# Deferred low halves of v: raw copies parked by the Scalar engine, a separate bank-release rule for v items, and a thinner set of windows whose leading one-hots the Scalar engine makes

A Trainium2 kernel in raw Bass, reviewed for correctness before it was run.

## The reference

~~~python
import numpy as np
import jax
import jax.numpy as jnp
def _softmax(x, axis=-1):
    return jax.nn.softmax(x, axis=axis)
def _gelu(x):
    return jax.nn.gelu(x, approximate=True)
def _silu(x):
    return jax.nn.silu(x)
def _sigmoid(x):
    return jax.nn.sigmoid(x)
def _layernorm(x, axis=-1, eps=1e-05):
    m = jnp.mean(x, axis=axis, keepdims=True)
    v = jnp.var(x, axis=axis, keepdims=True)
    return (x - m) / jnp.sqrt(v + eps)
def _scatter_add(tgt, idx, src, axis=0):
    return tgt.at[idx].add(src)
def _segment_sum(src, seg, n):
    return jax.ops.segment_sum(src, seg, n)
kernel_name = 'mk_gnn_preln_d2_gnn_r8_71c7cb'
def setup_inputs(seed: int=0):
    np.random.seed(seed)
    _w = jnp.asarray
    def _rec_inputs():
        import jax
        import jax.numpy as jnp
        _gk = jax.random.key(seed)
        x = -0.0002928 + 1 * jax.random.normal(jax.random.fold_in(_gk, 1), (1024, 512), jnp.float32)
        src = jax.random.randint(jax.random.fold_in(_gk, 2), (16384,), 0, 1024, jnp.int32)
        dst = jnp.minimum((1024 * jax.random.uniform(jax.random.fold_in(_gk, 3), (16384,)) ** 2.0).astype(jnp.int32), 8191)
        _o = jnp.argsort(dst, stable=True)
        src = src[_o]
        dst = dst[_o]
        return (x, src, dst)
    x, src, dst = _rec_inputs()
    def _L0_gnn_setup():
        import jax, jax.numpy as jnp
        import numpy as np
        NEG = -1000000.0
        key = jax.random.key(seed)
        ks = jax.random.split(key, 8)
        N, D_IN, D_Q, D_K, E = (1024, 512, 512, 512, 32768)
        s = 1.0 / np.sqrt(D_IN)
        return {'x': jax.random.normal(ks[0], (N, D_IN), dtype=jnp.float32), 'edge_index': jax.random.randint(ks[1], (2, E), 0, N, dtype=jnp.int64), 'Wq': jax.random.normal(ks[2], (D_IN, D_Q), dtype=jnp.float32) * s, 'bq': jax.random.normal(ks[3], (D_Q,), dtype=jnp.float32) * 0.01, 'Wk': jax.random.normal(ks[4], (D_IN, D_K), dtype=jnp.float32) * s, 'bk': jax.random.normal(ks[5], (D_K,), dtype=jnp.float32) * 0.01, 'Wv': jax.random.normal(ks[6], (D_IN, D_K), dtype=jnp.float32) * s, 'bv': jax.random.normal(ks[7], (D_K,), dtype=jnp.float32) * 0.01}
    _L0_gnn_all = _L0_gnn_setup()
    _L0_gnn_in = {k: v for k, v in _L0_gnn_all.items() if k in ('Wq', 'bq', 'Wk', 'bk', 'Wv', 'bv')}
    del _L0_gnn_all
    def _L1_gnn_setup():
        import jax, jax.numpy as jnp
        import numpy as np
        N = 1250
        E = 20000
        IN_C = 512
        HID = 512
        OUT_C = 512
        BN_EPS = 1e-05
        key = jax.random.key(seed)
        ks = jax.random.split(key, 8)
        x = jax.random.normal(ks[0], (N, IN_C), dtype=jnp.float32)
        src = jax.random.randint(ks[1], (E,), 0, N)
        off = jax.random.randint(ks[2], (E,), 1, N)
        dst = (src + off) % N
        edge_index = jnp.stack([src, dst]).astype(jnp.int64)
        W1 = jax.random.normal(ks[3], (IN_C, HID), dtype=jnp.float32) * (1.0 / np.sqrt(IN_C))
        b1 = jnp.zeros((HID,), dtype=jnp.float32)
        gamma = jnp.ones((HID,), dtype=jnp.float32)
        beta = jnp.zeros((HID,), dtype=jnp.float32)
        W2 = jax.random.normal(ks[4], (HID, OUT_C), dtype=jnp.float32) * (1.0 / np.sqrt(HID))
        b2 = jnp.zeros((OUT_C,), dtype=jnp.float32)
        return {'x': x, 'W1': W1, 'b1': b1, 'gamma': gamma, 'beta': beta, 'W2': W2, 'b2': b2, 'edge_index': edge_index}
    _L1_gnn_all = _L1_gnn_setup()
    _L1_gnn_in = {k: v for k, v in _L1_gnn_all.items() if k in ('W1', 'b1', 'gamma', 'beta', 'W2', 'b2')}
    del _L1_gnn_all
    return {'x': x, 'src': src, 'dst': dst, 'L0_gnn_Wq': _L0_gnn_in['Wq'], 'L0_gnn_bq': _L0_gnn_in['bq'], 'L0_gnn_Wk': _L0_gnn_in['Wk'], 'L0_gnn_bk': _L0_gnn_in['bk'], 'L0_gnn_Wv': _L0_gnn_in['Wv'], 'L0_gnn_bv': _L0_gnn_in['bv'], 'L1_gnn_W1': _L1_gnn_in['W1'], 'L1_gnn_b1': _L1_gnn_in['b1'], 'L1_gnn_gamma': _L1_gnn_in['gamma'], 'L1_gnn_beta': _L1_gnn_in['beta'], 'L1_gnn_W2': _L1_gnn_in['W2'], 'L1_gnn_b2': _L1_gnn_in['b2']}
def reference(x, src, dst, L0_gnn_Wq, L0_gnn_bq, L0_gnn_Wk, L0_gnn_bk, L0_gnn_Wv, L0_gnn_bv, L1_gnn_W1, L1_gnn_b1, L1_gnn_gamma, L1_gnn_beta, L1_gnn_W2, L1_gnn_b2):
    import jax
    import jax.numpy as jnp
    def _L0_gnn_ref(x, edge_index, Wq, bq, Wk, bk, Wv, bv):
        import jax, jax.numpy as jnp
        import numpy as np
        NEG = -1000000.0
        q = x @ Wq + bq
        k = x @ Wk + bk
        v = x @ Wv + bv
        N = x.shape[0]
        adj = jnp.zeros((N, N), dtype=x.dtype).at[edge_index[0], edge_index[1]].set(1.0)
        a = q @ k.T / jnp.sqrt(jnp.asarray(q.shape[-1], dtype=x.dtype))
        a = a * adj + (1.0 - adj) * NEG
        attn = jax.nn.softmax(a, axis=-1)
        return attn @ v
    def _L1_gnn_ref(x, W1, b1, gamma, beta, W2, b2, edge_index):
        import jax, jax.numpy as jnp
        import numpy as np
        N = 1250
        E = 20000
        IN_C = 512
        HID = 512
        OUT_C = 512
        BN_EPS = 1e-05
        n = x.shape[0]
        loops = jnp.arange(n, dtype=edge_index.dtype)
        src = jnp.concatenate([edge_index[0], loops])
        dst = jnp.concatenate([edge_index[1], loops])
        deg = jax.ops.segment_sum(jnp.ones_like(dst, dtype=x.dtype), dst, num_segments=n)
        dinv = jnp.where(deg > 0, deg ** (-0.5), 0.0)
        w = dinv[src] * dinv[dst]
        def agg(h):
            return jax.ops.segment_sum(w[:, None] * h[dst], src, num_segments=n)
        h = x @ W1 + b1
        h = agg(h)
        mu = jnp.mean(h, axis=0)
        var = jnp.var(h, axis=0)
        h = gamma * (h - mu) * jax.lax.rsqrt(var + BN_EPS) + beta
        h = jax.nn.relu(h)
        h = h @ W2 + b2
        h = agg(h)
        return h
    edge_index = jnp.stack([src, dst])
    h = jnp.maximum(_layernorm(x, axis=-1), 0.0)
    x = x + _L0_gnn_ref(h, edge_index, L0_gnn_Wq, L0_gnn_bq, L0_gnn_Wk, L0_gnn_bk, L0_gnn_Wv, L0_gnn_bv)
    h = jnp.maximum(_layernorm(x, axis=-1), 0.0)
    x = x + _L1_gnn_ref(h, L1_gnn_W1, L1_gnn_b1, L1_gnn_gamma, L1_gnn_beta, L1_gnn_W2, L1_gnn_b2, edge_index)
    return x
_drawn_inputs = setup_inputs
def setup_inputs(seed=0):
    import zlib
    import numpy as np
    out = dict(_drawn_inputs(seed))
    spreads = {'L1_gnn_b1': (0.0, 0.1),
     'L1_gnn_gamma': (1.0, 0.2),
     'L1_gnn_beta': (0.0, 0.1),
     'L1_gnn_b2': (0.0, 0.1)}
    factors = {'L0_gnn_bq': 64.0, 'L0_gnn_bk': 64.0, 'L0_gnn_bv': 6.618}
    for name, (base, spread) in spreads.items():
        noise = np.random.default_rng([zlib.crc32(name.encode()), seed]).standard_normal(out[name].shape)
        drawn = base * np.exp(spread * noise) if base else spread * noise
        out[name] = jnp.asarray(drawn.astype(out[name].dtype))
    for name, factor in factors.items():
        out[name] = (out[name] * factor).astype(out[name].dtype)
    return out
~~~

## The kernel before

This version passed the check below.

Parts that the change does not touch are left out, as marked.

~~~python
from contextlib import ExitStack
import concourse.bass as bass
from concourse import mybir
P = 128
N = 1024
D = 512
E = 16384
NT = N // P
KC = D // P
NCH = E // P
HALF = 512
WIN = 64
NW = N // WIN
LEAD = 2
ACT_LEADS = 3
ACT_LAST = 10
UNROLL = 3
PAD = 4
ROUNDS = NW * (2 + NCH // UNROLL)
RING = 4
ORDER = (14, 15) + tuple(range(14))
ITEM_BANKS = 6
LOADS = 2
WARM = 26
XT = 4
ADJ = 2
P_UNIT = 32768.0
H_UNIT = 2048.0
EXACT = 4096.0
SCALE = float(D) ** -0.5
NEG = -1.0e6
EPS = 1e-5
ALU = mybir.AluOpType
ACT = mybir.ActivationFunctionType
AX = mybir.AxisListType
# ... lines 36 to 41 left out
def gnn_kernel(nc, x, src, dst, Wq, bq, Wk, bk, Wv, bv, W1, b1, gamma, beta, W2, b2, out):
    ctx = ExitStack()
    def sb(name, shape, dt, where=ctx):
        return where.enter_context(nc.sbuf_tensor(name, shape, dt))
    def shared(*groups):
        made = []
        for g in groups:
# ... lines 49 to 63 left out
    hold("region_qh", 32)
    WT, pT, h16, h16T, w_row, _, w2, _, hrow, _, w2_raw, g32 = shared(
        [("WT", [P, 2, 2, KC, D], F32R)],
        [("pT", [P, 2, NT, P], F32R), ("h16", [P, 2, D], F16), ("h16T", [P, 2, KC, P], F16), ("w_row", [P, D], F32),
         ("unused", [P, D], F32), ("w2", [P, 2, KC, D], F32R)],
        [("pT_place", [P, 2, 2, NT, P], F32R), ("hrow", [P, KC, D], F32)],
        [("pT_place2", [P, 2, 2, NT, P], F32R), ("w2_raw", [P, 2, KC, D], F32)],
        [("g32", [P, KC, N], F32)])
    hold("region_WT", 32)
    v, zT, edge_i, edge_f, chunk1, hit, reach = shared(
        [("v", [P, NT, 2, D], F32R)], [("zT", [P, 2, KC, N], F32R)],
        [("edge_i", [P, 2, P], I32), ("edge_f", [P, 2, P], F32), ("chunk1", [P, 2, NCH], F32),
         ("hit", [P, 2, NCH], F32), ("reach", [P, 2, NCH], F32)])
    hold("region_v", 32)
    T = sb("T", [P, 2, N], F32)
    cnt16 = sb("cnt16", [P, NT, NT, P], I16)
    adj, lead_oh = shared([("adj", [P, ADJ, N], I16)], [("lead_oh", [P, 2, LEAD, HALF], BF16)])
    hold("region_adj", 4)
    xt = sb("xt", [P, XT, D], F32)
# ... lines 83 to 126 left out
    ps = ctx.enter_context(nc.psum_tensor("ps", [P, 8, HALF], F32))
    bank = lambda b: ps[:, b, :]
    sem_names = """
    ident_zeroed ident_ready zeros_ready pad_ready iota_ready tables_ready consts
    dst_in src_in ext_ready ext_ps edge_f_ready ecol_ps ecol_ready drel_ready lim_ready lim_ps bounds_ready
    x_in0 x_in1 x_in2 x_in3 qk_bias_in bcol_in bias_in b1_in
    Wk_in0 Wk_in1 Wq_in0 Wq_in1 wB_in0 wB_in1 w2_in0 w2_in1 w_hi w_lo
    x_sums x_means x_squares ln_scale ln_coef h_ready item_ps item_hi item_lo uw_ready hw_second fill_ready
    ncol_ready lead_cols lead_dist lead_made onehots onehots_used c_done c16 loops_added adj_in0 adj_in1 adj_in2 adj_in3
    deg_ready degm_ready degm_ps flag_ready dinv_ready
    s_ps mask_set masked top_ready exp_done rinv_ready p16_hi p16_lo p16_hi_in p16_lo_in p_hi p_lo pv_ps xb_ready x1_ready
    bn_ready ln2_coef h2_ready h16_hi h16_lo h16_hi_in h16_lo_in h2T_hi h2T_lo w1_ps h1_tmp h1_hi h1_lo
    cnt_act cnt_dve bc_ps bc_ready agg1_ps g_ready g_stats z_coef z_ready z_hi z_lo
    w2_ps h2b_tmp h2b_hi h2b_lo agg2_ps out_ready out_done0 out_done1 out_done2 out_done3
    res_ready res_used pool_step dve_step
    """.split()
    S = {n: ctx.enter_context(nc.semaphore(n)) for n in sem_names}
    K, Q = 0, 1
    start = {("t", K, 0): 4, ("t", K, 1): 5, ("t", K, 2): 6, ("t", K, 3): 7, ("t", Q, 0): 2, ("t", Q, 1): 3,
             ("t", Q, 2): 4, ("t", Q, 3): 5, ("m", 0, 0): 6, ("m", 1, 0): 7, ("m", 2, 0): 2, ("m", 3, 0): 3,
             ("h", 0, 0): 4, ("h", 1, 0): 5, ("h", 2, 0): 6, ("h", 3, 0): 7}
    ahead = [[], [], [("v", 0, 0), ("v", 1, 0)], [("v", 2, 0), ("h", 4, 0)], [("v", 3, 0), ("h", 5, 0)],
             [("h", 6, 0), ("h", 7, 0)], [("v", 4, 0)], [("v", 5, 0)], [("v", 6, 0)], [("v", 7, 0)], [("q", 0, 0)],
             [("q", 0, 1)], [("q", 0, 2)], [("q", 0, 3)], [], [("w", 0, 0)]]
    final = {("q", 1, c): 4 + c for c in range(KC)}
    items = list(start) + sum(ahead, []) + list(final)
    nth = lambda item: items.index(item) + 1
    item_bank = lambda item: start.get(item, final.get(item, 2 + (items.index(item) - len(start)) % ITEM_BANKS))
    last_in = lambda b, end: max([n for n, other in enumerate(items[:end], 1) if item_bank(other) == b] + [0])
    drel = lambda i: (drel_first if i < NW // 2 else drel_second)[:, i % (NW // 2), :]
    row_of = lambda t: T[:, t // 2, t % 2 * D:(t % 2 + 1) * D] if t < KC else hrow[:, t - KC, :]
    def item_dest(item, part):
        what, n, c = item
        if what == "h":
            return hT[:, part, :, n * P:(n + 1) * P]
        if what == "t":
            return WT[:, n, part, :, c * P:(c + 1) * P]
        if what == "m":
            return M[:, part, n, :]
# ... lines 166 to 169 left out
        return v[:, n, part, :]
    def item_ps(item):
        ps_ = bank(item_bank(item))
        if item[0] in "ht":
# ... lines 174 to 176 left out
    w_hi_count = lambda i, j: i * LOADS + j + 1
    def weight_load(i, j, what):
        k = KC // LOADS
        w, raw = weights[i][1:3]
# ... lines 181 to 184 left out
    ACT_COUNTS, DVE_COUNTS = (0, 1, 2, 3), (4, 5, 6, 7)
    block = ctx.enter_context(nc.Block())
    @block.sync
    def _(sp):
        sp.dma_start(edge_i[:, 0, :], dst.rearrange("(c j) -> c j", j=P)).then_inc(S["dst_in"], 16)
        sp.dma_start(edge_i[:, 1, :], src.rearrange("(c j) -> c j", j=P)).then_inc(S["src_in"], 16)
        def load_x(n):
            if XT <= n < NT + XT:
                sp.wait_ge(S["h_ready"], n - XT + 1)
            if n >= NT + XT:
                sp.wait_ge(S["x1_ready"], n - NT - XT + 1)
            sp.dma_start(xt[:, n % XT, :], x[(n % NT) * P:(n % NT + 1) * P, :]).then_inc(S[f"x_in{n % XT}"], 16)
        def turn_counts(t):
            if t == 0:
                sp.wait_ge(S["c16"], 2 * NW)
            if t >= ADJ:
                sp.wait_ge(S["masked"], t - ADJ + 1)
# ... lines 202 to 221 left out
        for t in range(XT):
            load_x(NT + t)
        sp.wait_ge(S["item_ps"], nth(("v", NT - 1, 0)))
        load_w(1)
        sp.wait_ge(S["uw_ready"], 4)
        sp.dma_start(bias_row[:, 0, :], bv.rearrange("(o n) -> o n", o=1).to_broadcast([P, D])).then_inc(S["bias_in"], 16)
        sp.dma_start(bias_row[:, 1, :], b1.rearrange("(o n) -> o n", o=1).to_broadcast([P, D])).then_inc(S["b1_in"], 16)
# ... lines 229 to 261 left out
    def _(pool):
# ... lines 263 to 289 left out
        def ln1(t, last=True):
            p = slice(t, t + 2)
            pool.wait_ge(S["x_squares"], t + 2)
            step(pool.tensor_scalar(lnc[:, 1, p], xsum[:, 1, p], 1.0 / D, EPS, ALU.mult, ALU.add))
            if not last:
                pw(lnc[:, 2, p], lnc[:, 1, p], 2).then_inc(S["ln_scale"], 1)
                return
            step(pw(lnc[:, 2, p], lnc[:, 1, p], 2))
            pool.tensor_tensor(lnc[:, 3, p], lnc[:, 0, p], lnc[:, 2, p], ALU.mult).then_inc(S["ln_coef"], 2)
        def targets_of(i):
            pool.tensor_scalar(drel(i), dcol[:, :], float(-WIN * ORDER[i]), 0.0, ALU.add, ALU.add).then_inc(S["drel_ready"], 1)
        def lead_columns(i):
            bounds = pool.value_load(lohi[0:1, ORDER[i]:ORDER[i] + 1], min_val=256, max_val=257 * NCH)
            pool.tensor_copy(lead_col[:, i, :], ncol[:, bass.ds(bounds & (NCH - 1), LEAD)]).then_inc(S["lead_cols"], 1)
        pool.wait_ge(S["ecol_ready"], 2)
        pool.wait_ge(S["pad_ready"], 1)
# ... lines 306 to 311 left out
        ln1(4)
        ln1(6)
        pool.tensor_scalar(ncol[:, :], ecol[:, :], -1.0, 0.0, ALU.mult,
                           ALU.add).then_inc(S["ncol_ready"], 1)
        pool.wait_ge(S["ncol_ready"], 1)
        pool.wait_ge(S["bounds_ready"], 1)
        for i in range(ACT_LEADS, ACT_LAST):
            lead_columns(i)
        for i in range(8, NW):
            targets_of(i)
        pool.wait_ge(S["deg_ready"], 1)
        pw(dinv[:, :], deg[:, :], NT).then_inc(S["dinv_ready"], 1)
        def add_bv(t):
# ... lines 325 to 329 left out
        def ln2_coef(t):
            pool.wait_ge(S["bn_ready"], t + 1)
            step(pool.tensor_scalar(lnb[:, 0, t:t + 1], bnag[:, t, 1:2], 1.0, EPS, ALU.mult, ALU.add))
            step(pw(lnb[:, 1, t:t + 1], lnb[:, 0, t:t + 1], 1))
            pool.tensor_scalar(lnb[:, 2, t:t + 1], bnag[:, t, 0:1], lnb[:, 1, t:t + 1], -1.0, ALU.mult,
                               ALU.mult).then_inc(S["ln2_coef"], 1)
        for t in range(XT):
            add_bv(t)
        for t in range(NT):
            ln2_coef(t)
            if t + XT < NT:
                add_bv(t + XT)
        for c in range(KC):
# ... lines 343 to 349 left out
            pool.tensor_tensor(bnc[:, 3, c:c + 1], bcol[:, 1, c:c + 1], bnc[:, 0, c:c + 1],
                               ALU.subtract).then_inc(S["z_coef"], 1)
    @block.scalar
    def _(act):
        for j in range(LOADS):
            act.dma_start(half_of_qk(K, j), half_in_dram(Wk, j)).then_inc(S[f"Wk_in{j}"], 16)
        def split_w(i, loads=range(LOADS)):
            for j in loads:
                act.wait_ge(S[f"{weights[i][3]}{j}"], weights[i][4])
                act.activation(weight_load(i, j, "hi"), weight_load(i, j, "raw"),
                               ACT.Copy).then_inc(S["w_hi"], 1)
        def stats(t):
            if t == KC:
                act.wait_ge(S["item_ps"], nth(("m", KC - 1, 0)))
            for u in (t, t + 1):
                act.wait_ge(S[f"x_in{u % XT}"], 16 * (u // XT + 1))
                act.activation(row_of(u), xt[:, u % XT, :], ACT.Copy, accum_out=xsum[:, 0, u:u + 1]).then_inc(S["x_sums"], 1)
            act.wait_ge(S["x_sums"], t + 2)
            act.activation(lnc[:, 0, t:t + 2], xsum[:, 0, t:t + 2], ACT.Copy, scale=-1.0 / D).then_inc(S["x_means"], 2)
            act.wait_ge(S["x_means"], t + 2)
            for u in (t, t + 1):
                act.activation(row_of(u), xt[:, u % XT, :], ACT.Square, bias=lnc[:, 0, u:u + 1],
                               accum_out=xsum[:, 1, u:u + 1]).then_inc(S["x_squares"], 1)
        def layer_norm(t):
            act.wait_ge(S["ln_coef"], t + 1)
            act.activation(row_of(t), xt[:, t % XT, :], ACT.Relu,
                           bias=lnc[:, 3, t:t + 1], scale=lnc[:, 2, t:t + 1]).then_inc(S["h_ready"], 1)
        def counts(i):
            w = ORDER[i]
            rows = slice(w % 2 * WIN, (w % 2 + 1) * WIN)
            act.wait_ge(S["c_done"], i + 1)
            for a in range(2):
                act.activation(cnt16[rows, a * KC:(a + 1) * KC, w // 2, :],
                               ps[a * WIN:(a + 1) * WIN, i % 2, :].rearrange("p (s n) -> p s n", n=P), ACT.Copy,
                               accum_out=degp[rows, a, w // 2:w // 2 + 1]).then_inc(S["c16"], 1)
        def lead_onehots(i):
            n = i - ACT_LEADS + 1
            act.wait_ge(S["lead_cols"], n)
            for j in range(LEAD):
                act.activation(lead_oh[:, i % 2, j, :], iota[:, :], ACT.Abs,
                               bias=lead_col[:, i, j:j + 1]).then_inc(S["lead_dist"], 1)
            act.wait_ge(S["lead_dist"], LEAD * n)
            act.activation(lead_oh[:, i % 2, :, :], lead_oh[:, i % 2, :, :], ACT.Relu, bias=ones[:, 0:1],
                           scale=-1.0).then_inc(S["lead_made"], LEAD)
        def hi_of(item):
            what, n, c = item
            act.wait_ge(S["item_ps"], nth(item))
            if what == "q":
                if item == ("q", 0, 0):
                    act.wait_ge(S["uw_ready"], 4)
                if item == ("q", 1, 0):
                    act.wait_ge(S["c_done"], NW)
                act.activation(item_dest(item, 0), item_ps(item), ACT.Identity,
                               bias=uw[:, 0, c:c + 1]).then_inc(S["item_hi"], 1)
            else:
                act.activation(item_dest(item, 0), item_ps(item), ACT.Copy).then_inc(S["item_hi"], 1)
        def mask_fill(t):
            act.wait_ge(S["fill_ready"], t // KC + 1)
            if t >= 2:
                act.wait_ge(S["p16_lo"], t - 1)
            act.activation(T[:, t % 2, :], zerob[:, 0:1].to_broadcast([P, N]), ACT.Identity,
                           bias=fill[:, t:t + 1]).then_inc(S["mask_set"], 1)
        for item in list(start)[:8]:
            hi_of(item)
# ... lines 414 to 423 left out
        for i in range(NW):
            for item in ahead[i]:
                hi_of(item)
            if i == 2:
                for t in range(KC, NT):
                    layer_norm(t)
            if ACT_LEADS <= i + 1 < ACT_LAST:
                lead_onehots(i + 1)
            counts(i)
            if i == 1:
                stats(4)
                stats(6)
        hi_of(("q", 1, 0))
# ... lines 437 to 442 left out
        def p16_hi(t):
            act.wait_ge(S["exp_done"], t + 1)
            if t >= 1:
                act.wait_ge(S["p16_hi_in"], 16 * t)
            act.activation(p16[:, 0, :], T[:, t % 2, :], ACT.Copy, scale=P_UNIT).then_inc(S["p16_hi"], 1)
        def p_hi(t):
            act.wait_ge(S["p16_hi_in"], 16 * (t + 1))
            if t >= 1:
                act.wait_ge(S["pv_ps"], t)
            act.activation(pT[:, 0, :, :], p16T[:, 0, :, :], ACT.Copy, scale=1.0 / P_UNIT).then_inc(S["p_hi"], 1)
        def h2_relu(t):
            act.wait_ge(S["ln2_coef"], t + 1)
# ... lines 455 to 464 left out
        def h16_hi(t):
            act.wait_ge(S["h2_ready"], t + 1)
            if t >= 1:
                act.wait_ge(S["h16_hi_in"], 16 * t)
            act.activation(h16[:, 0, :], ht[:, :], ACT.Copy, scale=H_UNIT).then_inc(S["h16_hi"], 1)
        def h1_hi(t):
            act.wait_ge(S["h1_tmp"], t + 1)
            act.activation(qh[:, t, 0, :], vb[:, t % 2, :], ACT.Copy, scale=dinv[:, t:t + 1]).then_inc(S["h1_hi"], 1)
        def count_parts(blocks):
            for b in blocks:
                act.activation(cnt[:, b, :].rearrange("p (s n) -> p s n", n=P), cnt16[:, :, b, :], ACT.Copy).then_inc(S["cnt_act"], 1)
        act.wait_ge(S["dinv_ready"], 1)
        for i in range(NT + 3):
# ... lines 478 to 504 left out
            if i == NT + 1:
                act.wait_ge(S["bc_ps"], 1)
                act.activation(T[:, 1, :], ps[:, 4:6, :].rearrange("p a n -> p (a n)"),
                               ACT.Copy).then_inc(S["bc_ready"], 1)
            if i == NT:
                act.wait_ge(S["fill_ready"], 2)
                split_w(2)
            if i == NT - 1:
# ... lines 513 to 515 left out
        for c in range(KC):
# ... lines 517 to 519 left out
            act.wait_ge(S["z_ready"], c + 1)
            act.activation(zT[:, 0, c, :], g32[:, c, :], ACT.Copy).then_inc(S["z_hi"], 1)
        for t in range(NT):
            act.wait_ge(S["h2b_tmp"], t + 1)
            act.activation(qh[:, t, 0, :], vb[:, t % 2, :], ACT.Copy, scale=dinv[:, t:t + 1]).then_inc(S["h2b_hi"], 1)
    @block.vector
    def _(dve):
# ... lines 527 to 535 left out
        dve.tensor_reduce(ext[:, 0:1], edge_i[:, 0, :], AX.X, ALU.min)
        dve.tensor_reduce(ext[:, 1:2], edge_i[:, 0, :], AX.X, ALU.max).then_inc(S["ext_ready"], 1)
        dve.wait_ge(S["src_in"], 16)
        step(dve.tensor_scalar(edge_f[:, 1, :], edge_i[:, 1, :], float(HALF), float(N), ALU.is_ge, ALU.mult))
# ... lines 540 to 560 left out
        def split_w(i, j):
            dve.wait_ge(S["w_hi"], w_hi_count(i, j))
            dve.tensor_tensor(weight_load(i, j, "lo"), weight_load(i, j, "raw"),
                              weight_load(i, j, "hi").bitcast(F32), ALU.subtract).then_inc(S["w_lo"], 1)
        def lo_of(item):
            what, n, c = item
            dve.wait_ge(S["item_hi"], nth(item))
            hi = item_dest(item, 0).bitcast(F32)
            if what == "w":
                times_w_row(range(KC)).then_inc(S["item_lo"], 1)
            elif what == "q":
                dve.scalar_tensor_tensor(out=item_dest(item, 1), in0=item_ps(item),
                                         scalar=uw[:, 0, c:c + 1], in1=hi, op0=ALU.add,
                                         op1=ALU.subtract).then_inc(S["item_lo"], 1)
            else:
                dve.tensor_tensor(item_dest(item, 1), item_ps(item), hi, ALU.subtract).then_inc(S["item_lo"], 1)
        made = dve.alloc_register("made")
        dve.reg_mov(made, 0)
        dve.wait_ge(S["pad_ready"], 1)
        dve.wait_ge(S["iota_ready"], 1)
        dve.wait_ge(S["consts"], 1)
        def bounds_of(i):
            return dve.value_load(lohi[0:1, ORDER[i]:ORDER[i] + 1], min_val=256, max_val=257 * NCH)
        def chunks_of(i, c, count, src=True):
            k = dve.snap(made, min_val=0, max_val=ROUNDS)
            slot = k & (RING - 1)
# ... lines 587 to 592 left out
                              drel(i)[:, bass.ds(c, count)].rearrange("p (o u) -> p o u", o=1).to_broadcast(
                                  [P, P, count]), ALU.is_equal).then_inc(S["onehots"], 1)
            dve.reg_add(made, made, 1)
        def onehots(i, bounds):
            first, end = bounds & (NCH - 1), bounds >> 8
            dve.wait_ge(S["drel_ready"], i + 1)
            chunks_of(i, first, LEAD, not ACT_LEADS <= i < ACT_LAST)
            with dve.Fori(first + LEAD, end, UNROLL) as c:
                chunks_of(i, c, UNROLL)
        def columns_of_biases(n, ks):
            if (n, ks) == (K, (0, 1)):
                dve.wait_ge(S["qk_bias_in"], 32)
            for k in ks:
# ... lines 606 to 608 left out
            if (n, ks) == (Q, (2, 3)):
                ins = dve.scalar_tensor_tensor(out=bias_row[:, 0, :], in0=bias_row[:, 0, :], scalar=1.0,
                                               in1=bias_row[:, 1, :], op0=ALU.mult, op1=ALU.mult, accum_out=bqbk[:, 0:1])
            ins.then_inc(S["uw_ready"], 1)
        def times_w_row(blocks):
            for t in blocks:
                ins = dve.scalar_tensor_tensor(out=row_of(t), in0=row_of(t), scalar=1.0, in1=w_row[:, :], op0=ALU.mult,
                                               op1=ALU.mult, accum_out=hw[:, 0, t:t + 1])
            return ins
        def mask_level(blocks):
            if blocks.start == 0:
                dve.wait_ge(S["uw_ready"], 4)
                dve.wait_ge(S["item_lo"], nth(("w", 0, 0)))
            else:
                dve.wait_ge(S["hw_second"], 1)
            step(dve.tensor_scalar(hw[:, 1, blocks], hw[:, 0, blocks], bqbk[:, 0:1], -1.0, ALU.add, ALU.mult))
            dve.tensor_scalar(fill[:, blocks], hw[:, 1, blocks], NEG / SCALE, None, ALU.add).then_inc(S["fill_ready"], 1)
        early = list(start)
        for item in early[:2]:
# ... lines 628 to 635 left out
        dve.wait_ge(S["lim_ps"], 1)
        dve.tensor_scalar(lohi[0:1, :], bank(0)[0:1, 0:NW], float(NCH), None, ALU.add).then_inc(S["bounds_ready"], 1)
        dve.wait_ge(S["bounds_ready"], 1)
        bounds = bounds_of(0)
# ... lines 640 to 645 left out
        bounds = bounds_of(2)
        dve.wait_ge(S["ln_scale"], 1)
        dve.tensor_tensor(lnc[:, 3, 2:4], lnc[:, 0, 2:4], lnc[:, 2, 2:4], ALU.mult).then_inc(S["ln_coef"], 2)
        split_w(0, 1)
        for item in early[8:14]:
            lo_of(item)
        after = bounds_of(3)
        for item in early[14:]:
            lo_of(item)
        for i in range(2, NW):
            for item in ahead[i - 2]:
                lo_of(item)
            now = bounds
            bounds = after if i == 2 else bounds_of(i + 1) if i + 1 < NW else None
            onehots(i, now)
            if 6 <= i <= 9:
                columns_of_biases(K if i < 8 else Q, (0, 1) if i % 2 == 0 else (2, 3))
        for i in range(NW - 2, NW):
            for item in ahead[i]:
                lo_of(item)
        mask_level(slice(0, KC))
        dve.wait_ge(S["c16"], 2 * NW)
        step(dve.scalar_tensor_tensor(out=deg[:, :], in0=degp[:, 0, :], scalar=1.0, in1=degp[:, 1, :], op0=ALU.add,
                                      op1=ALU.add))
        dve.tensor_reduce(degm[:, 0:1], deg[:, :], AX.X, ALU.max).then_inc(S["degm_ready"], 1)
        dve.sem_inc(S["deg_ready"], 1)
        lo_of(("q", 1, 0))
        def large_flag():
            dve.wait_ge(S["degm_ps"], 1)
            step(dve.tensor_reduce(degm[0:1, 1:2], bank(6)[0:1, 0:P], AX.X, ALU.max))
            step(dve.tensor_scalar(degm[0:1, 2:3], degm[0:1, 1:2], EXACT, None, ALU.is_gt))
            dve.tensor_copy(flag[0:1, 0:1], degm[0:1, 2:3]).then_inc(S["flag_ready"], 1)
        def mask_and_max(t):
            dve.wait_ge(S["mask_set"], t + 1)
# ... lines 680 to 685 left out
            step(dve.tensor_reduce(smx[:, 0, t:t + 1], T[:, t % 2, :], AX.X, ALU.max))
            dve.tensor_scalar(smx[:, 1, t:t + 1], smx[:, 0, t:t + 1], -SCALE, None, ALU.mult).then_inc(S["top_ready"], 1)
        def p16_lo(t):
            dve.wait_ge(S["p16_hi"], t + 1)
            if t >= 1:
                dve.wait_ge(S["p16_lo_in"], 16 * t)
            dve.scalar_tensor_tensor(out=p16[:, 1, :], in0=T[:, t % 2, :], scalar=P_UNIT, in1=p16[:, 0, :], op0=ALU.mult,
                                     op1=ALU.subtract).then_inc(S["p16_lo"], 1)
            dve.wait_ge(S["exp_done"], t + 1)
            dve.reciprocal(smx[:, 3, t:t + 1], smx[:, 2, t:t + 1]).then_inc(S["rinv_ready"], 1)
        def p_lo(t):
            dve.wait_ge(S["p16_lo_in"], 16 * (t + 1))
            if t >= 1:
                dve.wait_ge(S["pv_ps"], t)
            dve.tensor_scalar(pT[:, 1, :, :], p16T[:, 1, :, :], 1.0 / P_UNIT, None, ALU.mult).then_inc(S["p_lo"], 1)
        def residual(t):
            n = NT + t
# ... lines 703 to 717 left out
        def h16_lo(t):
# ... lines 719 to 721 left out
            dve.scalar_tensor_tensor(out=h16[:, 1, :], in0=ht[:, :], scalar=H_UNIT, in1=h16[:, 0, :], op0=ALU.mult,
                                     op1=ALU.subtract).then_inc(S["h16_lo"], 1)
        def h1_tmp(t):
            dve.wait_ge(S["w1_ps"], t + 1)
            dve.tensor_tensor(vb[:, t % 2, :], bank(7), bias_row[:, 1, :], ALU.add).then_inc(S["h1_tmp"], 1)
        def h1_lo(t):
            dve.wait_ge(S["h1_hi"], t + 1)
            dve.scalar_tensor_tensor(out=qh[:, t, 1, :], in0=vb[:, t % 2, :], scalar=dinv[:, t:t + 1],
                                     in1=qh[:, t, 0, :].bitcast(F32), op0=ALU.mult,
                                     op1=ALU.subtract).then_inc(S["h1_lo"], 1)
        def count_parts(blocks):
            for b in blocks:
                dve.tensor_copy(cnt[:, b, :].rearrange("p (s n) -> p s n", n=P), cnt16[:, :, b, :]).then_inc(S["cnt_dve"], 1)
        dve.wait_ge(S["b1_in"], 16)
        for i in range(NT + 3):
# ... lines 737 to 753 left out
                split_w(2, 0)
                split_w(2, 1)
            if 3 <= i < NT:
                h1_lo(i - 3)
            if i == 0:
                large_flag()
                p16_lo(0)
                lo_of(("q", 1, 1))
                split_w(1, 0)
            if i == 1:
                p_lo(0)
                p16_lo(1)
                lo_of(("q", 1, 2))
# ... lines 767 to 769 left out
            if i == 2:
                times_w_row((6, 7)).then_inc(S["hw_second"], 1)
                mask_level(slice(KC, NT))
            if i == NT - 1:
# ... lines 774 to 781 left out
        def z_lo(c):
            dve.wait_ge(S["z_hi"], c + 1)
            dve.tensor_tensor(zT[:, 1, c, :], g32[:, c, :], zT[:, 0, c, :].bitcast(F32),
                              ALU.subtract).then_inc(S["z_lo"], 1)
        dve.wait_ge(S["flag_ready"], 1)
        large = dve.value_load(flag[0:1, 0:1], min_val=0, max_val=1)
        def rest_of_counts(g, cols, h_cols=None):
            with dve.If(large > 0):
                with dve.Fori(0, NT) as d:
# ... lines 791 to 795 left out
                    dve.tensor_tensor(res[:, 0:w].rearrange("p (s n) -> p s n", n=P),
                                      cnt16[:, cols.start // P:cols.stop // P, bass.ds(d, 1), :].rearrange(
                                          "p s t n -> p (s t) n"),
                                      cnt[:, bass.ds(d, 1), cols].rearrange("p t (s n) -> p (t s) n", n=P).bitcast(F32),
                                      ALU.subtract).then_inc(S["res_ready"], 1)
        dve.wait_ge(S["cnt_act"], len(ACT_COUNTS))
        dve.wait_ge(S["bc_ready"], 1)
        for c in range(KC):
# ... lines 804 to 817 left out
        for t in range(NT + 1):
# ... lines 819 to 823 left out
            if t >= 1:
                u = t - 1
                dve.wait_ge(S["h2b_hi"], u + 1)
                dve.scalar_tensor_tensor(out=qh[:, u, 1, :], in0=vb[:, u % 2, :], scalar=dinv[:, u:u + 1],
                                         in1=qh[:, u, 0, :].bitcast(F32), op0=ALU.mult,
                                         op1=ALU.subtract).then_inc(S["h2b_lo"], 1)
        for t in range(NT):
            rest_of_counts(2 * KC + t, slice(t * P, (t + 1) * P))
# ... lines 832 to 837 left out
    def _(pe):
        def three(out_, stat, mov, first, last):
            pe.matmul(out_, stat(1), mov(0), start=first, stop=False)
            pe.matmul(out_, stat(0), mov(1), start=False, stop=False)
# ... lines 842 to 850 left out
        pe.sem_inc(S["onehots_used"], RING)
        used = pe.alloc_register("used")
        pe.reg_mov(used, 0)
        def make(item):
            what, n, c = item
            i = nth(item)
            if last_in(item_bank(item), i - 1):
                pe.wait_ge(S["item_lo"], last_in(item_bank(item), i - 1))
            if what in "htw":
                if what == "h":
                    pe.wait_ge(S["h_ready"], n + 1)
                elif what == "t":
                    pe.wait_ge(S[f"{'Wk' if n == K else 'Wq'}_in{c // 2}"], 16)
                    if item_bank(item) == 3:
                        pe.wait_ge(S["ecol_ready"], 2)
                else:
                    pe.wait_ge(S["uw_ready"], 4)
                for k in range(KC):
                    at = slice(k * P, (k + 1) * P)
                    rows = (row_of(n)[:, at] if what == "h" else qk_raw[:, n, c, at] if what == "t" else
                            uw[:, 1, k:k + 1].to_broadcast([P, P]))
                    m = pe.transpose(bank(item_bank(item))[:, at], rows, ident[:, :])
                m.then_inc(S["item_ps"], 1)
                return
            if what == "m":
                pe.wait_ge(S["item_lo"], nth(("t", Q, n)))
            else:
                pe.wait_ge(S["item_lo"], nth(("h", n if what == "v" else 4 * n + 3, 0)))
            if item == ("v", 0, 0):
                pe.wait_ge(S["w_lo"], LOADS)
            if item == ("q", 1, 2):
                pe.wait_ge(S["flag_ready"], 1)
            for k in range(KC):
                if what == "v":
                    m = three(bank(item_bank(item)), lambda a: hT[:, a, k, n * P:(n + 1) * P],
                              lambda a: wB[:, a, k, :], k == 0, k == KC - 1)
                elif what == "m":
                    m = three(bank(item_bank(item)), lambda a: WT[:, Q, a, k, n * P:(n + 1) * P],
                              lambda a: WT[:, K, a, k, :], k == 0, k == KC - 1)
                else:
                    m = three(bank(item_bank(item)), lambda a: M[:, a, k, c * P:(c + 1) * P],
                              lambda a: hT[:, a, k, n * HALF:(n + 1) * HALF], k == 0, k == KC - 1)
            m.then_inc(S["item_ps"], 1)
        def bounds_of(i):
            return pe.value_load(lohi[0:1, ORDER[i]:ORDER[i] + 1], min_val=256, max_val=257 * NCH)
        def chunks(i, count, first):
            k = pe.snap(used, min_val=0, max_val=ROUNDS)
            slot = k & (RING - 1)
            pe.wait_ge(S["onehots"], k + 1)
            for j in range(count):
                m = pe.matmul(ps[:, i % 2, :], dst_oh[:, bass.ds(slot, 1), :, j].rearrange("p a n -> p (a n)"),
                              lead_oh[:, i % 2, j, :] if first and ACT_LEADS <= i < ACT_LAST else
                              src_oh[:, bass.ds(slot, 1), j, :].rearrange("p a n -> p (a n)"), start=first and j == 0,
                              stop=False, skip_group_check=True)
            m.then_inc(S["onehots_used"], 1)
            pe.reg_add(used, used, 1)
        def counts(i, bounds):
            if i >= 2:
                pe.wait_ge(S["c16"], 2 * (i - 1))
            if ACT_LEADS <= i < ACT_LAST:
                pe.wait_ge(S["lead_made"], LEAD * (i - ACT_LEADS + 1))
            first, end = bounds & (NCH - 1), bounds >> 8
            chunks(i, LEAD, True)
            with pe.Fori(first + LEAD, end, UNROLL):
                chunks(i, UNROLL, False)
            pe.matmul(ps[:, i % 2, 0:32], zerob[:, :], zerob[:, 0:32], start=False, stop=True,
                      skip_group_check=True).then_inc(S["c_done"], 1)
# ... lines 918 to 943 left out
                for item in early[12:]:
                    make(item)
        make(("q", 1, 0))
        def scores(t):
            if t == 0:
                pe.wait_ge(S["c16"], 2 * NW)
                pe.wait_ge(S["item_lo"], nth(("q", 0, KC - 1)))
            if t == 4:
                pe.wait_ge(S["item_lo"], len(items))
            if t >= 2:
                pe.wait_ge(S["masked"], t - 1)
            for n in range(2):
                for k in range(KC):
                    m = three(bank(2 * (t % 2) + n), lambda a: qh[:, t, a, k * P:(k + 1) * P],
                              lambda a: hT[:, a, k, n * HALF:(n + 1) * HALF], k == 0, k == KC - 1)
            m.then_inc(S["s_ps"], 1)
        def weighted_v(t):
            pe.wait_ge(S["p_hi"], t + 1)
            pe.wait_ge(S["p_lo"], t + 1)
            if t >= 1:
                pe.wait_ge(S["x1_ready"], t)
            for k in range(NT):
                m = three(bank(4), lambda a: pT[:, a, k, :], lambda a: v[:, k, a, :], k == 0, k == NT - 1)
            m.then_inc(S["pv_ps"], 1)
        def times_w1(t):
            pe.wait_ge(S["h2T_hi"], t + 1)
            pe.wait_ge(S["h2T_lo"], t + 1)
            if t == 0:
                pe.wait_ge(S["w_lo"], 2 * LOADS)
                pe.wait_ge(S["item_lo"], len(items))
            if t >= 1:
                pe.wait_ge(S["h1_tmp"], t)
            for k in range(KC):
                m = three(bank(7), lambda a: hnT[:, a, k * P:(k + 1) * P], lambda a: wB[:, a, k, :],
                          k == 0, k == KC - 1)
            m.then_inc(S["w1_ps"], 1)
# ... lines 980 to 985 left out
        def agg1(groups, ds):
            for g in groups:
                c, n = divmod(g, 2)
                for d in ds:
                    if g == 0:
                        pe.wait_ge(S["h1_lo"], d + 1)
                        if d in ACT_COUNTS:
                            pe.wait_ge(S["cnt_act"], ACT_COUNTS.index(d) + 1)
                        else:
                            pe.wait_ge(S["cnt_dve"], DVE_COUNTS.index(d) + 1)
                    for a in (1, 0):
                        last = d == NT - 1 and a == 0
# ... lines 998 to 1000 left out
                        m = pe.matmul(bank(g), qh[:, d, a, c * P:(c + 1) * P],
                                      cnt[:, d, n * HALF:(n + 1) * HALF], start=(d == 0 and a == 1), stop=last)
                if NT - 1 in ds:
                    m.then_inc(S["agg1_ps"], 1)
        for i in range(NT):
            scores(i)
            if i == 0:
                pe.wait_ge(S["degm_ready"], 1)
                pe.wait_ge(S["item_lo"], last_in(6, nth(("q", 1, 0))))
                pe.transpose(bank(6)[:, 0:P], degm[:, 0:1].to_broadcast([P, P]), ident[:, :]).then_inc(S["degm_ps"], 1)
                make(("q", 1, 1))
            if i == 1:
                make(("q", 1, 2))
                make(("q", 1, 3))
            if i >= 1:
# ... lines 1016 to 1081 left out
_INS = ["x", "src", "dst", "L0_gnn_Wq", "L0_gnn_bq", "L0_gnn_Wk", "L0_gnn_bk", "L0_gnn_Wv", "L0_gnn_bv",
        "L1_gnn_W1", "L1_gnn_b1", "L1_gnn_gamma", "L1_gnn_beta", "L1_gnn_W2", "L1_gnn_b2"]
def kernel(**inputs):
# ... lines 1085 to 1089 left out
    for name in _INS:
        a = np.ascontiguousarray(inputs[name])
        arrays[name + "_in"] = a
        args.append(nc.dram_tensor(name + "_in", a.shape, mybir.dt.from_np(a.dtype), kind="ExternalInput").ap())
    args.append(nc.dram_tensor("out_0", (N, D), F32, kind="ExternalOutput").ap())
# ... lines 1095 to 1098 left out
~~~

## The change

The Vector engine is the busy one during the sixteen count windows, so the subtraction giving the low half of each `v` block moves out of that loop. The Scalar engine copies the PSUM result twice, rounded into `v[:, n, 0, :]` and raw into the low half's place through the alias `v_raw`, and that second copy frees the bank. The Vector engine subtracts in place after the windows, before `weighted_v` needs the result. In exchange the Scalar engine makes leading one-hots for windows 3, 5, 7 and 9 only, the low half of `("q", 0, 3)` moves behind the loop, and the Pool engine's `add_bv` waits for the first six subtractions.

~~~diff
--- before.py
+++ after.py
@@ -11,10 +11,9 @@
 HALF = 512
 WIN = 64
 NW = N // WIN
 LEAD = 2
-ACT_LEADS = 3
-ACT_LAST = 10
+ACT_LEADS = (3, 5, 7, 9)
 UNROLL = 3
 PAD = 4
 ROUNDS = NW * (2 + NCH // UNROLL)
 RING = 4
@@ -69,10 +68,10 @@
         [("pT_place", [P, 2, 2, NT, P], F32R), ("hrow", [P, KC, D], F32)],
         [("pT_place2", [P, 2, 2, NT, P], F32R), ("w2_raw", [P, 2, KC, D], F32)],
         [("g32", [P, KC, N], F32)])
     hold("region_WT", 32)
-    v, zT, edge_i, edge_f, chunk1, hit, reach = shared(
-        [("v", [P, NT, 2, D], F32R)], [("zT", [P, 2, KC, N], F32R)],
+    v, v_raw, zT, edge_i, edge_f, chunk1, hit, reach = shared(
+        [("v", [P, NT, 2, D], F32R)], [("v_raw", [P, NT, 2, D], F32)], [("zT", [P, 2, KC, N], F32R)],
         [("edge_i", [P, 2, P], I32), ("edge_f", [P, 2, P], F32), ("chunk1", [P, 2, NCH], F32),
          ("hit", [P, 2, NCH], F32), ("reach", [P, 2, NCH], F32)])
     hold("region_v", 32)
     T = sb("T", [P, 2, N], F32)
@@ -130,9 +129,9 @@
     ident_zeroed ident_ready zeros_ready pad_ready iota_ready tables_ready consts
     dst_in src_in ext_ready ext_ps edge_f_ready ecol_ps ecol_ready drel_ready lim_ready lim_ps bounds_ready
     x_in0 x_in1 x_in2 x_in3 qk_bias_in bcol_in bias_in b1_in
     Wk_in0 Wk_in1 Wq_in0 Wq_in1 wB_in0 wB_in1 w2_in0 w2_in1 w_hi w_lo
-    x_sums x_means x_squares ln_scale ln_coef h_ready item_ps item_hi item_lo uw_ready hw_second fill_ready
+    x_sums x_means x_squares ln_scale ln_coef h_ready item_ps item_hi item_lo v_raw v_lo uw_ready hw_second fill_ready
     ncol_ready lead_cols lead_dist lead_made onehots onehots_used c_done c16 loops_added adj_in0 adj_in1 adj_in2 adj_in3
     deg_ready degm_ready degm_ps flag_ready dinv_ready
     s_ps mask_set masked top_ready exp_done rinv_ready p16_hi p16_lo p16_hi_in p16_lo_in p_hi p_lo pv_ps xb_ready x1_ready
     bn_ready ln2_coef h2_ready h16_hi h16_lo h16_hi_in h16_lo_in h2T_hi h2T_lo w1_ps h1_tmp h1_hi h1_lo
@@ -150,10 +149,18 @@
              [("q", 0, 1)], [("q", 0, 2)], [("q", 0, 3)], [], [("w", 0, 0)]]
     final = {("q", 1, c): 4 + c for c in range(KC)}
     items = list(start) + sum(ahead, []) + list(final)
     nth = lambda item: items.index(item) + 1
+    split_items = [item for item in items if item[0] != "v"]
+    nth_lo = lambda item: split_items.index(item) + 1
     item_bank = lambda item: start.get(item, final.get(item, 2 + (items.index(item) - len(start)) % ITEM_BANKS))
-    last_in = lambda b, end: max([n for n, other in enumerate(items[:end], 1) if item_bank(other) == b] + [0])
+    def left_bank(b, end):
+        before = [other for other in items[:end] if item_bank(other) == b]
+        if not before:
+            return None
+        if before[-1][0] == "v":
+            return S["v_raw"], before[-1][1] + 1
+        return S["item_lo"], nth_lo(before[-1])
     drel = lambda i: (drel_first if i < NW // 2 else drel_second)[:, i % (NW // 2), :]
     row_of = lambda t: T[:, t // 2, t % 2 * D:(t % 2 + 1) * D] if t < KC else hrow[:, t - KC, :]
     def item_dest(item, part):
         what, n, c = item
@@ -314,9 +321,9 @@
         pool.tensor_scalar(ncol[:, :], ecol[:, :], -1.0, 0.0, ALU.mult,
                            ALU.add).then_inc(S["ncol_ready"], 1)
         pool.wait_ge(S["ncol_ready"], 1)
         pool.wait_ge(S["bounds_ready"], 1)
-        for i in range(ACT_LEADS, ACT_LAST):
+        for i in ACT_LEADS:
             lead_columns(i)
         for i in range(8, NW):
             targets_of(i)
         pool.wait_ge(S["deg_ready"], 1)
@@ -332,8 +339,9 @@
             step(pool.tensor_scalar(lnb[:, 0, t:t + 1], bnag[:, t, 1:2], 1.0, EPS, ALU.mult, ALU.add))
             step(pw(lnb[:, 1, t:t + 1], lnb[:, 0, t:t + 1], 1))
             pool.tensor_scalar(lnb[:, 2, t:t + 1], bnag[:, t, 0:1], lnb[:, 1, t:t + 1], -1.0, ALU.mult,
                                ALU.mult).then_inc(S["ln2_coef"], 1)
+        pool.wait_ge(S["v_lo"], 6)
         for t in range(XT):
             add_bv(t)
         for t in range(NT):
             ln2_coef(t)
@@ -382,15 +390,15 @@
                 act.activation(cnt16[rows, a * KC:(a + 1) * KC, w // 2, :],
                                ps[a * WIN:(a + 1) * WIN, i % 2, :].rearrange("p (s n) -> p s n", n=P), ACT.Copy,
                                accum_out=degp[rows, a, w // 2:w // 2 + 1]).then_inc(S["c16"], 1)
         def lead_onehots(i):
-            n = i - ACT_LEADS + 1
+            n = ACT_LEADS.index(i) + 1
             act.wait_ge(S["lead_cols"], n)
             for j in range(LEAD):
-                act.activation(lead_oh[:, i % 2, j, :], iota[:, :], ACT.Abs,
+                act.activation(lead_oh[:, n % 2, j, :], iota[:, :], ACT.Abs,
                                bias=lead_col[:, i, j:j + 1]).then_inc(S["lead_dist"], 1)
             act.wait_ge(S["lead_dist"], LEAD * n)
-            act.activation(lead_oh[:, i % 2, :, :], lead_oh[:, i % 2, :, :], ACT.Relu, bias=ones[:, 0:1],
+            act.activation(lead_oh[:, n % 2, :, :], lead_oh[:, n % 2, :, :], ACT.Relu, bias=ones[:, 0:1],
                            scale=-1.0).then_inc(S["lead_made"], LEAD)
         def hi_of(item):
             what, n, c = item
             act.wait_ge(S["item_ps"], nth(item))
@@ -402,8 +410,10 @@
                 act.activation(item_dest(item, 0), item_ps(item), ACT.Identity,
                                bias=uw[:, 0, c:c + 1]).then_inc(S["item_hi"], 1)
             else:
                 act.activation(item_dest(item, 0), item_ps(item), ACT.Copy).then_inc(S["item_hi"], 1)
+            if what == "v":
+                act.activation(v_raw[:, n, 1, :], item_ps(item), ACT.Copy).then_inc(S["v_raw"], 1)
         def mask_fill(t):
             act.wait_ge(S["fill_ready"], t // KC + 1)
             if t >= 2:
                 act.wait_ge(S["p16_lo"], t - 1)
@@ -426,9 +436,9 @@
                 hi_of(item)
             if i == 2:
                 for t in range(KC, NT):
                     layer_norm(t)
-            if ACT_LEADS <= i + 1 < ACT_LAST:
+            if i + 1 in ACT_LEADS:
                 lead_onehots(i + 1)
             counts(i)
             if i == 1:
                 stats(4)
@@ -563,8 +573,10 @@
             dve.tensor_tensor(weight_load(i, j, "lo"), weight_load(i, j, "raw"),
                               weight_load(i, j, "hi").bitcast(F32), ALU.subtract).then_inc(S["w_lo"], 1)
         def lo_of(item):
             what, n, c = item
+            if what == "v":
+                return
             dve.wait_ge(S["item_hi"], nth(item))
             hi = item_dest(item, 0).bitcast(F32)
             if what == "w":
                 times_w_row(range(KC)).then_inc(S["item_lo"], 1)
@@ -573,8 +585,14 @@
                                          scalar=uw[:, 0, c:c + 1], in1=hi, op0=ALU.add,
                                          op1=ALU.subtract).then_inc(S["item_lo"], 1)
             else:
                 dve.tensor_tensor(item_dest(item, 1), item_ps(item), hi, ALU.subtract).then_inc(S["item_lo"], 1)
+        def v_lo(blocks):
+            for n in blocks:
+                dve.wait_ge(S["item_hi"], nth(("v", n, 0)))
+                dve.wait_ge(S["v_raw"], n + 1)
+                dve.tensor_tensor(v[:, n, 1, :], v_raw[:, n, 1, :], v[:, n, 0, :].bitcast(F32),
+                                  ALU.subtract).then_inc(S["v_lo"], 1)
         made = dve.alloc_register("made")
         dve.reg_mov(made, 0)
         dve.wait_ge(S["pad_ready"], 1)
         dve.wait_ge(S["iota_ready"], 1)
@@ -595,9 +613,9 @@
             dve.reg_add(made, made, 1)
         def onehots(i, bounds):
             first, end = bounds & (NCH - 1), bounds >> 8
             dve.wait_ge(S["drel_ready"], i + 1)
-            chunks_of(i, first, LEAD, not ACT_LEADS <= i < ACT_LAST)
+            chunks_of(i, first, LEAD, i not in ACT_LEADS)
             with dve.Fori(first + LEAD, end, UNROLL) as c:
                 chunks_of(i, c, UNROLL)
         def columns_of_biases(n, ks):
             if (n, ks) == (K, (0, 1)):
@@ -617,9 +635,9 @@
             return ins
         def mask_level(blocks):
             if blocks.start == 0:
                 dve.wait_ge(S["uw_ready"], 4)
-                dve.wait_ge(S["item_lo"], nth(("w", 0, 0)))
+                dve.wait_ge(S["item_lo"], nth_lo(("w", 0, 0)))
             else:
                 dve.wait_ge(S["hw_second"], 1)
             step(dve.tensor_scalar(hw[:, 1, blocks], hw[:, 0, blocks], bqbk[:, 0:1], -1.0, ALU.add, ALU.mult))
             dve.tensor_scalar(fill[:, blocks], hw[:, 1, blocks], NEG / SCALE, None, ALU.add).then_inc(S["fill_ready"], 1)
@@ -652,16 +670,16 @@
         after = bounds_of(3)
         for item in early[14:]:
             lo_of(item)
         for i in range(2, NW):
-            for item in ahead[i - 2]:
+            for item in ahead[i - 2] if i < NW - 1 else []:
                 lo_of(item)
             now = bounds
             bounds = after if i == 2 else bounds_of(i + 1) if i + 1 < NW else None
             onehots(i, now)
             if 6 <= i <= 9:
                 columns_of_biases(K if i < 8 else Q, (0, 1) if i % 2 == 0 else (2, 3))
-        for i in range(NW - 2, NW):
+        for i in range(NW - 3, NW):
             for item in ahead[i]:
                 lo_of(item)
         mask_level(slice(0, KC))
         dve.wait_ge(S["c16"], 2 * NW)
@@ -669,8 +687,9 @@
                                       op1=ALU.add))
         dve.tensor_reduce(degm[:, 0:1], deg[:, :], AX.X, ALU.max).then_inc(S["degm_ready"], 1)
         dve.sem_inc(S["deg_ready"], 1)
         lo_of(("q", 1, 0))
+        v_lo(range(0, 6))
         def large_flag():
             dve.wait_ge(S["degm_ps"], 1)
             step(dve.tensor_reduce(degm[0:1, 1:2], bank(6)[0:1, 0:P], AX.X, ALU.max))
             step(dve.tensor_scalar(degm[0:1, 2:3], degm[0:1, 1:2], EXACT, None, ALU.is_gt))
@@ -756,8 +775,9 @@
             if 3 <= i < NT:
                 h1_lo(i - 3)
             if i == 0:
                 large_flag()
+                v_lo(range(6, NT))
                 p16_lo(0)
                 lo_of(("q", 1, 1))
                 split_w(1, 0)
             if i == 1:
@@ -853,10 +873,11 @@
         pe.reg_mov(used, 0)
         def make(item):
             what, n, c = item
             i = nth(item)
-            if last_in(item_bank(item), i - 1):
-                pe.wait_ge(S["item_lo"], last_in(item_bank(item), i - 1))
+            left = left_bank(item_bank(item), i - 1)
+            if left:
+                pe.wait_ge(*left)
             if what in "htw":
                 if what == "h":
                     pe.wait_ge(S["h_ready"], n + 1)
                 elif what == "t":
@@ -872,11 +893,11 @@
                     m = pe.transpose(bank(item_bank(item))[:, at], rows, ident[:, :])
                 m.then_inc(S["item_ps"], 1)
                 return
             if what == "m":
-                pe.wait_ge(S["item_lo"], nth(("t", Q, n)))
+                pe.wait_ge(S["item_lo"], nth_lo(("t", Q, n)))
             else:
-                pe.wait_ge(S["item_lo"], nth(("h", n if what == "v" else 4 * n + 3, 0)))
+                pe.wait_ge(S["item_lo"], nth_lo(("h", n if what == "v" else 4 * n + 3, 0)))
             if item == ("v", 0, 0):
                 pe.wait_ge(S["w_lo"], LOADS)
             if item == ("q", 1, 2):
                 pe.wait_ge(S["flag_ready"], 1)
@@ -898,18 +919,18 @@
             slot = k & (RING - 1)
             pe.wait_ge(S["onehots"], k + 1)
             for j in range(count):
                 m = pe.matmul(ps[:, i % 2, :], dst_oh[:, bass.ds(slot, 1), :, j].rearrange("p a n -> p (a n)"),
-                              lead_oh[:, i % 2, j, :] if first and ACT_LEADS <= i < ACT_LAST else
+                              lead_oh[:, (ACT_LEADS.index(i) + 1) % 2, j, :] if first and i in ACT_LEADS else
                               src_oh[:, bass.ds(slot, 1), j, :].rearrange("p a n -> p (a n)"), start=first and j == 0,
                               stop=False, skip_group_check=True)
             m.then_inc(S["onehots_used"], 1)
             pe.reg_add(used, used, 1)
         def counts(i, bounds):
             if i >= 2:
                 pe.wait_ge(S["c16"], 2 * (i - 1))
-            if ACT_LEADS <= i < ACT_LAST:
-                pe.wait_ge(S["lead_made"], LEAD * (i - ACT_LEADS + 1))
+            if i in ACT_LEADS:
+                pe.wait_ge(S["lead_made"], LEAD * (ACT_LEADS.index(i) + 1))
             first, end = bounds & (NCH - 1), bounds >> 8
             chunks(i, LEAD, True)
             with pe.Fori(first + LEAD, end, UNROLL):
                 chunks(i, UNROLL, False)
@@ -946,11 +967,11 @@
         make(("q", 1, 0))
         def scores(t):
             if t == 0:
                 pe.wait_ge(S["c16"], 2 * NW)
-                pe.wait_ge(S["item_lo"], nth(("q", 0, KC - 1)))
+                pe.wait_ge(S["item_lo"], nth_lo(("q", 0, KC - 1)))
             if t == 4:
-                pe.wait_ge(S["item_lo"], len(items))
+                pe.wait_ge(S["item_lo"], len(split_items))
             if t >= 2:
                 pe.wait_ge(S["masked"], t - 1)
             for n in range(2):
                 for k in range(KC):
@@ -959,8 +980,10 @@
             m.then_inc(S["s_ps"], 1)
         def weighted_v(t):
             pe.wait_ge(S["p_hi"], t + 1)
             pe.wait_ge(S["p_lo"], t + 1)
+            if t == 0:
+                pe.wait_ge(S["v_lo"], NT)
             if t >= 1:
                 pe.wait_ge(S["x1_ready"], t)
             for k in range(NT):
                 m = three(bank(4), lambda a: pT[:, a, k, :], lambda a: v[:, k, a, :], k == 0, k == NT - 1)
@@ -969,9 +992,9 @@
             pe.wait_ge(S["h2T_hi"], t + 1)
             pe.wait_ge(S["h2T_lo"], t + 1)
             if t == 0:
                 pe.wait_ge(S["w_lo"], 2 * LOADS)
-                pe.wait_ge(S["item_lo"], len(items))
+                pe.wait_ge(S["item_lo"], len(split_items))
             if t >= 1:
                 pe.wait_ge(S["h1_tmp"], t)
             for k in range(KC):
                 m = three(bank(7), lambda a: hnT[:, a, k * P:(k + 1) * P], lambda a: wB[:, a, k, :],
@@ -1005,9 +1028,9 @@
         for i in range(NT):
             scores(i)
             if i == 0:
                 pe.wait_ge(S["degm_ready"], 1)
-                pe.wait_ge(S["item_lo"], last_in(6, nth(("q", 1, 0))))
+                pe.wait_ge(*left_bank(6, nth(("q", 1, 0))))
                 pe.transpose(bank(6)[:, 0:P], degm[:, 0:1].to_broadcast([P, P]), ident[:, :]).then_inc(S["degm_ps"], 1)
                 make(("q", 1, 1))
             if i == 1:
                 make(("q", 1, 2))
~~~

## The check

The check is the build for the chip, then a run in the instruction-level simulator with its race detector on. The run must end, and the outputs must be finite and agree with the reference within bounds. The ways it can end:

A. it passes
B. a data race: two accesses to the same memory (SBUF, PSUM or DRAM) that nothing orders, a PSUM bank conflict among them
C. a semaphore race: a wait that different increments can meet, or an increment or clear that is not ordered with a wait and can change what the wait sees
D. deadlock or hang: instructions wait on each other for ever, whether the build finds the cycle, the simulator stops, or the run times out
E. NaN or inf turns up in an output or on the way
F. wrong values: finite, but they differ from the reference by more than the check allows
G. a read of memory that was never written or still holds another tile's data, or an access out of bounds
H. the build refuses the kernel: no space, an operand or instruction that the hardware rules do not allow, or a check of the builder such as low-precision accumulation
I. the chip stops the program with an error

## The review, before the run

**Renumbering of `item_lo`.** There are 37 items, 8 of them v, so `split_items` has 29. The Vector engine's order is the 16 starts, then h4..h7 (17–20), q00..q03 (21–24), w (25) and q10..q13 (26–29). This matches `nth_lo`. The loop handles `ahead[0..12]` (`if i < NW - 1 else []`) and the tail `range(NW - 3, NW)` handles 13, 14 and 15, so nothing is skipped or repeated. `scores(4)` and `times_w1(0)` wait for 29, which is reached. `item_hi` and `item_ps` still count every item, and their waits keep `nth`.

**Bank release.** `left_bank` gives:
- h6 (bank 2): `v_raw` 1; h7 (3): `v_raw` 2; v4 (4): `v_raw` 3; v6 (6): `v_raw` 4.
- q02 (4): `v_raw` 5; q03 (5): `v_raw` 6; w (6): `v_raw` 7; q13 (7): `v_raw` 8.
- v5 (5): `item_lo` 17; v7 (7): 18; q00: 19; q01: 20; q10 (4): 23; q11 (5): 24; q12 (6): 25.

The Scalar engine emits v blocks in order 0..7, so count n+1 names block n. Its rounded copy precedes the raw copy in the same FIFO, so `v_raw` covers both PSUM reads. The kernel already relies on such in-order completion (`ext[:, 0:1]` is signalled by the increment for `ext[:, 1:2]`). The degree transpose waits on `left_bank(6, 34)`, which is w at 25, as before.

**The new writer of region_v.** This place deserves the least trust. If the group is packed in order, `v[:, 0, 1, :]` is bytes 2048–4095, where `chunk1` and `hit` lie. The Vector engine used to overwrite them; now the Scalar engine does, earlier. Its write waits for `item_ps` 17. The v0 matmul behind that waits for `nth_lo(("h", 0, 0))` = 13, which the Vector engine increments after it has passed `dve.wait_ge(S["lim_ps"], 1)`. Edge setup and the PE's limit read are therefore ordered first.

**`v_lo`.** It waits for `item_hi` and `v_raw` n+1, and reads and writes the same elements in place at equal offsets, as `times_w_row` already does. The output dtype is F32R and the raw alias is F32 of identical shape, 32 KiB, equal to `hold("region_v", 32)`. `weighted_v(0)` waits for `v_lo` 8; that implies the high halves too. `zT` still comes after the weighted sums.

**Deadlock.**
- Pool waits for `v_lo` 6 only after issuing `dinv_ready`. The Vector engine reaches 6 after `lo_of(("q", 1, 0))`, needing only the count windows, `uw_ready` and earlier work, nothing from `add_bv`.
- Blocks 6 and 7 follow `large_flag`, which needs `degm_ps`. The PE issues that after `scores(0)`, needing `item_lo` 24 and 25, both already issued.
- Delaying q03 blocks nobody inside the loop: w needs `v_raw` 7 and q10 needs 23.

**Leading one-hots.** Windows 3, 5, 7, 9 give n = 1..4 and slots 1, 0, 1, 0; the PE uses `(ACT_LEADS.index(i) + 1) % 2`, the same slots. Window 7's write to slot 1 is issued after `counts(5)`, hence after `c_done` 6, when window 3 is finished. Window 9 follows `c_done` 8, past window 5. Pool increments `lead_cols` four times in the same order, and `lead_made` reaches 2n. Windows 4, 6, 8 now get source one-hots through the same ring and `onehots_used` guard as windows 0–2.

**Build.** About 121 semaphores are used, of the 256 on the core, of which some are reserved. A semaphore and a tensor share the name `v_raw`; they are different kinds of object. Hidden lines could still name `ACT_LAST` or `last_in` (the size of `lead_col`, for instance) or hold an old `item_lo` count; every visible use was converted.

**Numerics.** Raw minus rounded is the same fp32 subtraction from the same PSUM value. The one-hots are exact.

Chances: A 89%, B 4%, C 1%, D 2%, E 0.5%, F 1%, G 0.5%, H 1.5%, I 0.5%.

Forecast: A

## The result

The version passed the check. It also gave the right result on a Trainium2 chip.

## Why

**Two counters replace one, and every wait was renumbered.** `items` has 37 entries, 8 of them v. `lo_of` now returns at once for v, so `item_lo` ends at 29. All visible waits on it use `nth_lo(...)`, `len(split_items)` or `left_bank`.

One wait left as `len(items)` would have hung. In `scores(4)` the PE would wait for 37, while the Vector engine's increments stop at 29. A leftover `nth` of an item behind the first v, with a reachable value, would wait for too late an item; it would hang too where the PE makes that item only later, as v7 waiting for 24, the low half of q03, would. The Vector engine's order still matches `split_items`: the loop takes `ahead[0]` to `ahead[12]`, and `range(NW - 3, NW)` takes 13, 14 and 15.

**Bank release.** `return S["v_raw"], before[-1][1] + 1` is right because the v blocks stand in `items` in the order 0 to 7, and `hi_of` increments `v_raw` once per block in that order.
- h6 (bank 2) waits for `v_raw` 1 and h7 (bank 3) for 2.
- v4 waits for 3, v6 for 4, q02 for 5, q03 for 6, w for 7 and `("q", 1, 3)` for 8.

Both PSUM reads of a v block are on the Scalar engine, and the raw copy is second. The Trainium skill's page "PSUM — Partial Sum Buffer" calls that engine's queue strict FIFO. Releasing the bank on the first copy's increment would have let the PE write the bank during the second. The page says such an overlap is not arbitrated.

**The low half in place.** `v_lo` waits for `item_hi` and for `v_raw` n+1, then reads `v_raw[:, n, 1, :]` and writes the same bytes as `v[:, n, 1, :]`. Input and output have the same shape and offsets.

The F32 alias matters. Raw data written through the F32R view would be treated as a rounded half, as `v[:, n, 0, :]` is, and the subtraction would lose its remainder. How F32R rounds is taken from the split scheme in the code; a version without the alias was not run.

**Consumer of the low half.** `item_lo` no longer counts the v items, so `weighted_v` has `pe.wait_ge(S["v_lo"], NT)`. The visible Vector order also puts `v_lo(range(6, NT))` in trip i = 0, ahead of `p_lo(0)` in trip i = 1, and the PE already waits for `p_lo`. Moving `v_lo` behind `p_lo(0)` would have left the new wait as the only guard.

**Earlier overwrite of the edge scratch.** The Scalar engine now writes `v[:, 0, 1, :]`, probably over `chunk1` and `hit`. The chain is:
- the write waits for `item_ps` 17;
- the v0 matmul behind that waits for `item_lo` 13;
- the Vector engine issues increment 13 in `early[8:14]`, after `dve.wait_ge(S["lim_ps"], 1)`.

The layout made by `shared` is inferred, since its body is left out.

**Leading one-hots.** The Scalar engine writes slot `n % 2` with n = 1 to 4 for windows 3, 5, 7 and 9. The PE reads `(ACT_LEADS.index(i) + 1) % 2`, the same slots 1, 0, 1, 0. Had one side kept `i % 2`, they would have disagreed at windows 5 and 9, because all four windows are odd.

**No cycle.** In Pool's order, `dinv_ready` comes before `pool.wait_ge(S["v_lo"], 6)`. In the Vector engine's order, `deg_ready` comes before `v_lo(range(0, 6))`. Nothing visible between those two needs `add_bv`. Blocks 6 and 7 follow `large_flag`, whose `degm_ps` the PE issues after `scores(0)`; that needs `item_lo` 24 and 25, both issued earlier.

**Not settled.** No run leaves out a single wait, so which ones are strictly needed is not run. No timing is shown, so whether the change is faster is open. The body of `add_bv` is left out, so whether Pool's new wait orders data cannot be told.

## On a chip

The check counts a PSUM bank conflict that nothing orders as a data race, and none was reported. The Trainium skill's page "PSUM — Partial Sum Buffer" says that two engines meeting on one bank and quadrant raise an error, and that colliding reads mostly return wrong data. The chip run shown gave the right result, so this did not show there. The time that `v_lo`, with two SBUF inputs, may cost beside Pool work is not shown by any run.

## The review in hindsight

The forecast of A was right. The deciding step was the renumbering: "There are 37 items, 8 of them v, so `split_items` has 29", followed by a value for each later bank hand-over and a check that the Vector engine emits in that order. It closed both the hang and the early-release suspicion.

It named the new writer of region_v as the place of least trust and closed it with the chain from `item_ps` 17 through `item_lo` 13 to `lim_ps`, with the packing stated as a condition.

There is one small gap. The list under "Bank release" starts at h6 and skips v0, v1, v2, h4, v3 and h5, as well as the bank reuses among the start items. Those six follow start items in banks 2 to 7 and wait for `item_lo` 11 to 16. The numbers are unchanged, since no v item comes before a start item. Nothing depended on the omission.

The remark that `weighted_v(0)` waits for `v_lo` 8 is correct, but it does not mention that `p_lo(0)` already follows `v_lo` in the Vector engine's program.

## What to carry to other kernels

When one kind of item stops incrementing a shared counter, recount the final total and every wait on it, and check that the producer still emits in the order in which the waits are numbered. When a PSUM bank's last reader moves to another engine, let the bank's next writer wait on that engine's last read. When a buffer slot's index rule changes, change it at the writer and at the reader, and compute both for each trip.
